# A change to a kernel

A Trainium2 kernel in raw Bass. Each change is traced through the code before it is run; then its result is given, and at the end why.

## The inputs

The reference program's inputs, by name, type and shape:

~~~text
x: float32 [12500, 64]
src: int32 [400000]
dst: int32 [400000]
edge_attr_32: float32 [400000, 32]
L0_gnn_W1: float32 [96, 64]
L0_gnn_b1: float32 [64]
L0_gnn_g1: float32 [64]
L0_gnn_be1: float32 [64]
L0_gnn_W2: float32 [64, 64]
L0_gnn_b2: float32 [64]
L0_gnn_Wu: float32 [128, 64]
L0_gnn_bu: float32 [64]
L0_gnn_gn: float32 [64]
L0_gnn_bn: float32 [64]
L1_gnn_W1: float32 [64, 256]
L1_gnn_b1: float32 [256]
L1_gnn_W2: float32 [256, 64]
L1_gnn_b2: float32 [64]
~~~

## The kernel

This version passes the check below. Parts that the changes do not touch are left out, as marked.

~~~python
import concourse.bass as bass
from concourse import mybir
from contextlib import ExitStack
def build_gnn(nc, x, src, dst, src_rows, dst_rows, dst_heads, head_cols, edge_quads, W1, b1, g1, be1, W2, b2, Wu, bu, gn, bn, M1, c1, M2, c2, out):
    f32, bf16, i32, i16 = mybir.dt.float32, mybir.dt.bfloat16, mybir.dt.int32, mybir.dt.int16
    ALU = mybir.AluOpType
    ACT = mybir.ActivationFunctionType
    X = mybir.AxisListType.X
    EPS = 1e-5
    N, F = x.shape
    ED = W1.shape[0] - F
    BLOCKS, BC = src.shape[1], src.shape[2]
    EB = 128 * BC
    UN = 4
    ROUNDS = -(-BLOCKS // UN)
    WIN = 40
# ... lines 17 to 19 left out
    TP = max(t for t in range(1, 129) if N % t == 0)
    T = N // TP
    Q = 4
    CH = 20 if T % 20 == 0 else Q
    CHUNKS = T // CH
    BQ = CH // Q
# ... lines 26 to 30 left out
    NT = -(-N // 128)
    TILES = 79
    T0 = NT - TILES
    GB = 78
# ... lines 35 to 46 stand in the diff
    with ctx:
        def sb(name, shape, dt=f32):
            return ctx.enter_context(nc.sbuf_tensor(name, shape, dt))
        def region(name, size):
            left = [sb(name, [128, size // 4]), 0]
            def view(shape, dt=f32):
                count = 1
                for n in shape[1:]:
                    count *= n
                words = (count * (2 if dt == bf16 else 4) + 3) // 4
                part = left[0][0:shape[0], left[1]:left[1] + words]
                left[1] += words
                assert left[1] <= size // 4, (name, left[1] * 4, size)
                if dt != f32:
                    part = part.bitcast(dt)[:, 0:count]
                if len(shape) > 2:
                    names = "abcd"[:len(shape) - 1]
                    part = part.rearrange(f"p ({' '.join(names)}) -> p {' '.join(names)}",
                                          **{k: n for k, n in zip(names[:-1], shape[1:-1])})
                return part
            def again(keep=0):
                left[1] = keep // 4
            return view, again
        def sem(name):
# ... lines 71 to 76 stand in the diff
        cT = sb("cT", [128, N + GW])
        src_all = sb("src_all", [128, BLOCKS, BC], i16)
        rel_all = sb("rel_all", [128, BLOCKS, BC], bf16)
        base_int = sb("base_int", [1, BLOCKS], i32)
        flag = sb("flag", [1, 1], i32)
        worst = sb("worst", [128, 8])
# ... lines 83 to 88 stand in the diff
        identb = sb("identb", [128, 128], bf16)
        off_i = sb("off_i", [128, NT], i32)
# ... lines 91 to 96 left out
        wu = sb("wu", [128, F])
# ... lines 98 to 104 left out
        rows = sb("rows", [1, 4, F])
        gb = sb("gb", [128, 2, F])
        ones = sb("ones", [1, 128])
        ident = sb("ident", [128, 128])
# ... lines 109 to 112 left out
        stat = sb("stat", [TP, 4, CH])
# ... lines 114 to 118 left out
        XB = T * F * 4
        UPD = XB + 5 * CH * F * 4 + 2 * Q * TP * 4
        SETUP = UPD + Q * F * 4
        room = max(SETUP + 4 * (COLS + 1) + 2 * COLS + 2 + 3 * 4 * KP + 1024, XB + 3 * HS * Q * TP * 4,
                   UPD + Q * F * 4 + GW * T * 2)
        view, again = region("node_buffers", room)
        xs = view([TP, T, F])
        xc = view([TP, CH, F])
        sqc = view([TP, CH, F])
        prow = view([TP, CH, F])
# ... lines 129 to 137 stand in the diff
        iol_i = view([128, 256], i32)
        ioh_i = view([128, 4 * T], i32)
        again(XB)
# ... lines 141 to 145 left out
        PAIR_SLOTS = 4
# ... lines 147 to 152 left out
        again(XB)
        HB = 3
        hid = view([128, HB, HS, Q * TP])
        feat = view([128, 2, Q * TP])
        again()
        cnt = [None] + [view([128, GW * T], bf16) for _ in range(2)]
# ... lines 159 to 166 stand in the diff
        part_i = view([128, KP], i32)
        part_f = view([128, KP])
# ... lines 169 to 171 left out
        again(SETUP)
# ... lines 173 to 176 left out
        view, again = region("edge_buffers", max(3 * F * T * 2, 3 * 4 * BLOCKS * BC + 1024))
        dst_all = view([128, BLOCKS, BC], i32)
        heads = view([128, BLOCKS, BC], i32)
# ... lines 180 to 195 left out
        hparts = view([TP, T, 3, F], bf16)
        ps = ctx.enter_context(nc.psum_tensor("ps", [128, 8, 512], f32))
        zp, tp, mp, ag = ([ps[:, 2 * k + i, :] for i in range(2)] for k in range(4))
        x_t = x.rearrange("(t p) f -> p t f", p=TP)
        out_t = out.rearrange("(t p) f -> p t f", p=TP)
        ptab_t = ptab.rearrange("(t p) f -> p t f", p=TP)
        xtab_t = xtab.rearrange("(t p) f -> p t f", p=TP)
        htab_t = htab.rearrange("(t p) f -> p t f", p=TP)
        def bcast(a, n):
            return a.unsqueeze(2).broadcast_to([a.shape[0], a.shape[1], n])
        def per_tile(a, n):
            return a.unsqueeze(1).broadcast_to([a.shape[0], n, a.shape[1]])
        NORM = 15
        def wait(eng, semaphore, value):
            if not isinstance(value, int) or value > 0:
                eng.wait_ge(semaphore, value)
# ... lines 212 to 222 left out
        RSTD = 12
        def rstd_step(v, k, total, y, t, result=None):
            if k == 0:
                return v.tensor_scalar(total, total, 1.0 / F, EPS, ALU.mult, ALU.add)
            if k == 1:
                return v.tensor_scalar(t.bitcast(i32), total.bitcast(i32), 1, None, ALU.logical_shift_right)
            if k == 2:
                return v.tensor_scalar(y.bitcast(i32), t.bitcast(i32), -1.0, float(0x5F3759DF), ALU.mult, ALU.add)
            if k % 3 == 0:
                return v.scalar_tensor_tensor(t, y, -0.5, y, ALU.mult, ALU.mult)
            if k % 3 == 1:
                return v.tensor_tensor(t, t, total, ALU.mult)
            return v.scalar_tensor_tensor(y if result is None or k + 1 < RSTD else result, t, 1.5, y, ALU.add, ALU.mult)
        def rstd(v, total, y, t, step, base):
            for k in range(RSTD):
                if k:
                    v.wait_ge(step, base + k)
                rstd_step(v, k, total, y, t).then_inc(step, 1)
            v.wait_ge(step, base + RSTD)
# ... lines 242 to 253 left out
        s_base = sem("block_bases_ready")
        s_test = sem("test_steps")
# ... lines 256 to 263 left out
        s_iota = sem("iota_ready")
# ... lines 265 to 267 left out
        s_wt = sem("worst_transposed")
# ... lines 269 to 283 left out
        with nc.Block() as block:
            @block.sync
            def _(sp):
# ... lines 287 to 337 left out
                sp.wait_ge(s_pst, 16 * CHUNKS)
                sp.wait_ge(s_pz, 16)
            @block.gpsimd
            def _(pool):
                pool.iota(iot[:, :], [[1, 128]], base=0, channel_multiplier=-1).then_inc(s_iota, 1)
                pool.iota(wint[:, :], [[1, WIN]], base=0, channel_multiplier=0).then_inc(s_iota, 1)
                pool.iota(number_i[:, :], [[0, 1]], base=0, channel_multiplier=1).then_inc(s_iota, 1)
                pool.iota(iol_i[:, :].rearrange("p (k e) -> p k e", e=2), [[1, 128], [0, 2]], base=0,
                          channel_multiplier=0).then_inc(s_iota, 1)
                pool.iota(ioh_i[:, 0:2 * T].rearrange("p (k e) -> p k e", e=2), [[1, T], [0, 2]], base=1,
# ... lines 348 to 353 stand in the diff
                    if k == 0:
                        pool.wait_ge(s_pl, 16 * g + 16)
                        pool.wait_ge(s_pz, 16)
                        return pool.tensor_copy(source, part_i[:, :])
                    if k == 1:
                        return pool.tensor_scalar(part_f[:, :], source, 1.0 / TP, -(TP - 1) / 2 / TP, ALU.mult, ALU.add)
# ... lines 360 to 380 left out
            def _(v):
# ... lines 382 to 384 left out
                v.memset(ones[:, :], 1.0).then_inc(s_const, 1)
                v.memset(hpad[:, :, 0:F], 0.0).then_inc(s_const, 1)
# ... lines 387 to 393 stand in the diff
                v.tensor_copy(winf[:, :], wint[:, :]).then_inc(s_const, 1)
                v.tensor_copy(iol[:, :, :].rearrange("p k e -> p (k e)"), iol_i[:, :]).then_inc(s_const, 1)
                v.tensor_copy(ioh[:, :, :].rearrange("p k e -> p (k e)"), ioh_i[:, :]).then_inc(s_const, 1)
                v.tensor_scalar(shift[:, :], number_i[:, :], 64.0, float(T + 1), ALU.is_ge, ALU.mult).then_inc(s_const, 1)
                def chunk(g):
                    v.wait_ge(s_x[g], 16)
                    xg = xs[:, g * CH:(g + 1) * CH, :]
                    v.tensor_reduce(stat[:, 0, :], xg, X, ALU.add).then_inc(s_norm, 1)
                    wait(v, s_norm, NORM * g + 1)
                    v.tensor_scalar(stat[:, 1, :], stat[:, 0, :], 1.0 / F, None, ALU.mult).then_inc(s_norm, 1)
# ... lines 404 to 435 left out
                def offsets():
                    v.wait_ge(s_dst, 16)
                    v.wait_ge(s_head, 16)
                    v.tensor_tensor(relc[:, :], columns_of(dst_all), columns_of(heads), ALU.subtract).then_inc(s_relc, 1)
                    v.wait_ge(s_relc, 1)
                    v.tensor_reduce(worst[:, 1:2], relc[:, :], X, ALU.max).then_inc(s_test, 1)
                def bases():
                    v.tensor_copy(base_int[:, :], heads[0:1, :, 0]).then_inc(s_base, 1)
                    v.tensor_tensor(rel_all[:, :, :], dst_all[:, :, :], bcast(heads[:, :, 0], BC),
# ... lines 445 to 451 stand in the diff
                    v.wait_ge(s_headk, 16)
                    v.tensor_copy(key_cnt[:, :], zp[1][0:125, 0:HEAD * KC]).then_inc(s_hk, 1)
                    for w in range(HEAD):
                        v.tensor_scalar(node[:, w, :], head_k[:, :], float(w), None, ALU.add).then_inc(s_hk, 1)
                    v.wait_ge(s_hk, 1 + HEAD)
                    v.tensor_scalar(node_hi[:, :, :], node[:, :, :], 1.0 / 128, -63.5 / 128, ALU.mult, ALU.add).then_inc(s_hk, 1)
                    v.wait_ge(s_hk, 2 + HEAD)
                    v.tensor_scalar(node_hi[:, :, :], node_hi[:, :, :], float(3 << 22), float(3 << 22),
                                    ALU.add, ALU.subtract).then_inc(s_hk, 1)
# ... lines 461 to 501 left out
                v.tensor_reduce(worst[:, 4:5], deg[:, :], X, ALU.max).then_inc(s_test, 1)
                v.wait_ge(s_tot, 1)
# ... lines 504 to 519 stand in the diff
            @block.scalar
            def _(a):
                def square(g):
                    wait(a, s_cen, 2 * g + 1)
                    a.activation(sqc[:, :, :], xc[:, :, :], ACT.Square).then_inc(s_sqd, 1)
                def relu(g):
                    wait(a, s_cen, 2 * g + 2)
                    wait(a, s_tr, BQ * g)
                    a.activation(hpad[:, :, F:2 * F], xc[:, :, :], ACT.Relu).then_inc(s_pad, 1)
# ... lines 529 to 559 left out
            def _(pe):
# ... lines 561 to 587 left out
                def chunk(g):
                    wait(pe, s_pad, g + 1)
                    turn(g, 0)
                    for q in range(BQ):
# ... lines 592 to 597 left out
                        for t in range(Q):
                            mm = pe.matmul(mp[q % 2][0:TP, t * F:(t + 1) * F], cols[F:2 * F, q % 2, t * TP:(t + 1) * TP],
# ... lines 600 to 606 left out
                for i in range(4 + BQ, HEAD * KC // HQ):
# ... lines 608 to 610 left out
                pe.matmul(ag[1][:, 0:NT], tri[:, :], deg[:, :], start=True, stop=False)
                pe.matmul(zp[0][:, 0:2 * F], ones[:, :], rows[:, 2:4, :].rearrange("o k f -> o (k f)"),
# ... lines 613 to 620 stand in the diff
                in_offset=bass.IndirectOffsetOnAxis(ap=idx[:, half, j, c:c + 1], axis=0)).then_inc(done, 16)
        def gather(pool, table, half, j, done):
            for c in range(BC):
                gather_column(pool, table, half, j, c, done)
        def edge_products(pe, j, o=None):
            o = zp[0] if o is None else o
            for k in range(QUADS):
                mm = pe.matmul(o[:, k * 4 * F:(k + 1) * 4 * F], ea[:, j, k, :], w1e[:, :], start=True, stop=True)
            return mm
        def transposes(pe, j, o=None):
            o = tp[0] if o is None else o
            for k in range(PAIRS):
                mm = pe.transpose(o[:, k * 128:(k + 1) * 128],
# ... lines 634 to 653 left out
        def one_hot(v, j, rel, of=None):
# ... lines 655 to 678 left out
        DB = 2 * UN
# ... lines 680 to 692 left out
        def flagged(eng):
            return eng.value_load(flag[0:1, 0:1], min_val=0, max_val=1)
# ... lines 695 to 706 left out
        g_mt = sem("l0_messages_by_feature")
# ... lines 708 to 711 left out
        g_even = sem("l0_even_sums_added")
        g_add = sem("l0_sums_added")
# ... lines 714 to 735 left out
        NORMED, TURN, HID, SECOND, FEAT, BACK, MSG, HOT, WSUM, WADD = 6, 8, 9, 10, 11, 12, 13, 12, 14, 15
        EARLY = 1
        AHEAD = 4
        def units_at(e, j, lag):
            at = e * DB + j - lag
            return range(units_before(at), units_before(at + 1))
        def tile_at(e, j, lag):
            at = e * DB + j - lag
            return tile_step.index(at) if at in tile_step else None
        def whole_round(e, j, back):
# ... lines 746 to 751 stand in the diff
                def step(e, j):
                    s, n = lagged(e, j, 0)
                    if there(n):
                        wait(sp, g_ep, n - UN + 1)
                        load_edges(sp, n, s, g_ea[s])
                    for u in units_at(e, j, STORE):
# ... lines 758 to 763 stand in the diff
                        sp.wait_ge(c_st[k], 16 * sum(u % STAGES == k for u in range(UNITS)))
            @block.gpsimd
            def _(pool):
# ... lines 767 to 785 left out
            def _(pe):
# ... lines 787 to 811 left out
                def step(e, j):
# ... lines 813 to 830 left out
                    if there(n):
                        wait(pe, g_mt, n + 1)
                        wait(pe, g_msg, n)
                        back_transposes(pe, (j - BACK) % 2).then_inc(g_bt, 1)
                    for u in units[1:2]:
                        pairs(u, 0)
                    s, n = lagged(e, j, SECOND)
                    if there(n):
                        wait(pe, g_h, n + 1)
                        wait(pe, g_mt, n)
                        second_products(pe, s).then_inc(g_m, 1)
                    for u in units[1:2]:
                        pairs(u, 1)
# ... lines 844 to 849 stand in the diff
                    rounds(step, WSUM)
            @block.scalar
            def _(a):
                def squares(e, j):
                    half, q = whole_round(e, j, 1)
                    if in_rounds(q):
                        wait(a, g_z, min(q * UN + UN, BLOCKS) if isinstance(q, int) else q * UN + UN)
                        wait(a, g_red, q)
                        a.activation(sq[:, :, :, :].rearrange("p j c f -> p (j c f)"),
                                     zb[:, half, :, :, :].rearrange("p j c f -> p (j c f)"), ACT.Square).then_inc(g_sq, 1)
# ... lines 860 to 871 left out
                def step(e, j):
# ... lines 873 to 891 left out
                    if there(n):
                        wait(a, g_m, n + 1)
                        wait(a, g_bt, n + 1 - 2)
                        messages_by_feature(a, (j - FEAT) % 2).then_inc(g_mt, 1)
                    for u in units[1:2]:
                        staged(u, 0)
                        staged(u, 1)
# ... lines 899 to 904 stand in the diff
                    rounds(step, MSG)
            @block.vector
            def _(v):
                def squares_summed(e, j):
                    _, q = whole_round(e, j, 1)
                    if in_rounds(q):
                        wait(v, g_sq, q + 1)
                        wait(v, g_n, q * UN)
                        v.tensor_reduce(st[:, 0, :], sq[:, :, :, :].rearrange("p j c f -> p (j c) f"), X,
                                        ALU.add).then_inc(g_red, 1)
                def chain(e, j, k):
                    _, q = whole_round(e, j, 1)
# ... lines 917 to 959 left out
                def count_hots(u):
                    b, at = u // GPS, slice(u % GPS * GP, (u % GPS + 1) * GP)
# ... lines 962 to 967 left out
                def step(e, j):
# ... lines 969 to 971 left out
                        mask(b)
# ... lines 973 to 978 stand in the diff
                        z_ready(e, j)
# ... lines 980 to 995 left out
                        normalised(e, j)
# ... lines 997 to 1002 stand in the diff
                    v.tensor_copy(high_numbers, ioh[:, :, 0]).then_inc(g_num, 1)
                    rounds(step, WADD)
        def general(layer, table):
# ... lines 1006 to 1101 left out
            with nc.Block() as block:
                @block.sync
                def _(sp):
                    with sp.If(flagged(sp) != 0):
                        sync(sp)
                @block.gpsimd
                def _(pool):
                    with pool.If(flagged(pool) != 0):
                        gpsimd(pool)
                @block.tensor
                def _(pe):
                    with pe.If(flagged(pe) != 0):
                        tensor(pe)
                @block.scalar
                def _(a):
                    with a.If(flagged(a) != 0):
                        scalar(a)
                @block.vector
                def _(v):
# ... lines 1121 to 1143 stand in the diff
        u_dst = sem("gathered_targets_loaded")
# ... lines 1145 to 1301 stand in the diff
        k_oh = sem("l1_one_hot_ready")
        k_sum = sem("l1_window_summed")
# ... lines 1304 to 1318 left out
            def _(pool):
                with pool.If(flagged(pool) == 0):
                    for n in range(GB):
                        wait(pool, k_idx, n + 1)
                        wait(pool, k_sum, n - UN + 1)
                        wait_alone(pool, "gpsimd")
                        gather(pool, htab, 0, n % UN, g_gat[n % UN])
            @block.sync
            def _(sp):
                with sp.If(flagged(sp) == 0):
                    for d in range(1, TILES):
                        wait(sp, d_sum, d - 2)
                        load_counts(sp, d)
            @block.scalar
            def _(a):
                def index(n):
                    wait(a, k_sum, n - UN + 1)
                    indices(a, n, 0, n % UN).then_inc(k_idx, 1)
                def raw_sums(d):
                    wait(a, d_sum, d + 1)
                    wait(a, d_turn, d)
                    a.activation(raw[:, :], wide[d % 2], ACT.Copy).then_inc(d_raw, 1)
                with a.If(flagged(a) == 0):
                    for n in range(UN):
                        index(n)
                    for d in range(TILES):
                        raw_sums(d)
                        if d + UN < GB:
                            index(d + UN)
# ... lines 1348 to 1460 left out
            def _(a):
                def relu(b):
                    wait(a, e_p, b + 1 - HB)
                    for h in range(HS):
                        wait(a, e_h, HS * b + h + 1)
                        a.activation(hid[:, b % HB, h, :], hp[b % 2][h], ACT.Relu, bias=c1col[:, h:h + 1]).then_inc(e_r, 1)
                def features(b):
                    wait(a, e_p, b + 1)
                    wait(a, e_o, b - 1)
                    a.activation(feat[:, b % 2, :], byf[b % 2], ACT.Identity, bias=c2col[:, :]).then_inc(e_f, 1)
                relu(0)
                for b in range(BATCHES):
                    if b + 1 < BATCHES:
                        relu(b + 1)
                    features(b)
            @block.vector
            def _(v):
                def up(b):
                    v.tensor_copy(cT[F:2 * F, nodes(b)], cT[0:F, nodes(b)]).then_inc(e_up, 1)
                def result(b):
                    xb = xs[:, b * Q:(b + 1) * Q, :]
                    wait(v, e_ld[b * Q // CH], 16)
                    wait(v, e_o, b + 1)
                    v.tensor_tensor(xb, xb, op[b % 2].rearrange("p (t f) -> p t f", t=Q), ALU.add).then_inc(e_x, 1)
                up(0)
                v.tensor_tensor(twin[:, :], ident[:, 0:F], ident[:, F:2 * F], ALU.add).then_inc(e_two, 1)
                up(1)
                for b in range(BATCHES):
                    if b + 2 < BATCHES:
                        up(b + 2)
                    result(b)
            @block.sync
            def _(sp):
                for g in range(CHUNKS):
                    sp.dma_start(xs[:, g * CH:(g + 1) * CH, :], xtab_t[:, g * CH:(g + 1) * CH, :]).then_inc(e_ld[g], 16)
                for b in range(BATCHES):
                    wait(sp, e_x, b + 1)
                    sp.dma_start(out_t[:, b * Q:(b + 1) * Q, :], xs[:, b * Q:(b + 1) * Q, :]).then_inc(e_st, 16)
                sp.wait_ge(e_st, 16 * BATCHES)
# ... lines 1500 to 1532 left out
~~~

## The check

Each version is built for the chip and then run in the instruction-level simulator with its race detector on. The run must end, and the outputs must be finite and agree with the reference within bounds. A version can fail by a data race, a semaphore race, a deadlock, NaN or inf, wrong values, a read of memory that it has not written, or a refusal by the build. The simulator fills memory that was never written with NaN and refuses most reads of bytes that still belong to an earlier tile.

## Change 1, to the kernel above

~~~diff
--- before.py
+++ after.py
@@ -35,12 +35,16 @@
     RATE = (13, 8)
     HEAD = 8
     HQ = 20
+    UC = 10
+    PARTS = T // UC
+    FIRST_FREE = [45 + 39 * k for k in range(PARTS - 1)]
     KC = COLS // 125
     KP = COLS // CHUNKS
     GP = 8
     GPS = 64 // GP
     GW = 128
     assert EB == 8 * 128 and COLS == 125 * KC and (HEAD * KC) % HQ == 0 and COLS % CHUNKS == 0 and GB <= BLOCKS and GB % 2 == 0
+    assert T % UC == 0 and UC % 2 == 0 and FIRST_FREE[-1] < BLOCKS
     assert CHUNKS == BQ and NT <= 98 and 4 * T <= 512 and (BLOCKS - 1) * BC < COLS <= BLOCKS * BC
     assert BC % 4 == 0 and T % CH == 0 and CH % Q == 0 and F == 64 and ED == 32 and TP * Q <= 512
     ctx = ExitStack()
@@ -71,6 +75,7 @@
             return ctx.enter_context(nc.semaphore(name))
         ptab = nc.dram_tensor("layer0_rows", (N, F), f32, kind="Internal").ap()
         htab = nc.dram_tensor("layer1_rows", (N, F), f32, kind="Internal").ap()
+        hptab = nc.dram_tensor("layer1_parts", (TP, T, 3 * F), bf16, kind="Internal").ap()
         xtab = nc.dram_tensor("residual_rows", (N, F), f32, kind="Internal").ap()
         ktab = nc.dram_tensor("source_keys", (E + SLOTS,), f32, kind="Internal").ap()
         ctab = nc.dram_tensor("stored_counts", (TILES, 128, GW * T), bf16, kind="Internal").ap()
@@ -83,6 +88,8 @@
         worst_row = sb("worst_row", [1, 1])
         number_i = sb("number_i", [128, 1], i32)
         shift = sb("shift", [128, 1])
+        limits = sb("limits", [128, PARTS - 1], i32)
+        ahead = sb("ahead", [128, PARTS - 1])
         one_col = sb("one_col", [128, 1], bf16)
         iol = sb("iol", [128, 128, 2], bf16)
         ioh = sb("ioh", [128, 2 * T, 2], bf16)
@@ -129,9 +136,6 @@
         cols = view([128, 2, Q * TP])
         hpad = view([TP, CH, 2 * F])
         b1q = view([1, Q, F])
-        again(XB + 3 * CH * F * 4 + 2 * Q * TP * 4)
-        upd = view([TP, CH, F])
-        rest = view([TP, CH, F])
         again(XB)
         iot = view([128, 128], i32)
         wint = view([128, WIN], i32)
@@ -159,8 +163,15 @@
         raw = view([128, 3 * F])
         again(room - GW * T * 2)
         cnt[0] = view([128, GW * T], bf16)
-        again(UPD)
-        buq = view([1, Q, F])
+        again()
+        xu = view([TP, UC, F])
+        upd = view([TP, UC, F])
+        xuc = view([TP, UC, F])
+        xsq = view([TP, UC, F])
+        hrow = view([TP, UC, F])
+        rest = view([TP, UC, F])
+        staged_parts = view([TP, UC, 3, F], bf16)
+        buq = view([1, UC // 2, F])
         again(SETUP)
         dst_n1 = view([128, COLS + 1], i32)
         relc = view([128, COLS], bf16)
@@ -348,6 +359,7 @@
                           channel_multiplier=0).then_inc(s_iota, 1)
                 pool.iota(ioh_i[:, 2 * T:4 * T].rearrange("p (k e) -> p k e", e=2), [[1, T], [0, 2]], base=T + 2,
                           channel_multiplier=0).then_inc(s_iota, 1)
+                pool.iota(limits[:, :], [[UC * TP, PARTS - 1]], base=UC * TP, channel_multiplier=0).then_inc(s_iota, 1)
                 pool.memset(part_f[:, :], 0.0).then_inc(s_key, 1)
                 def key_step(g, k):
                     source = part_i[:, :].bitcast(f32)
@@ -387,7 +399,7 @@
                 v.memset(cT[:, N:N + GW], 0.0).then_inc(s_const, 1)
                 v.memset(onesm[:, :], 1.0).then_inc(s_const, 1)
                 v.memset(one_col[:, :], 1.0).then_inc(s_const, 1)
-                v.wait_ge(s_iota, 6)
+                v.wait_ge(s_iota, 7)
                 v.tensor_scalar(ident[:, :], iot[:, :], 0.0, None, ALU.is_equal).then_inc(s_const, 1)
                 v.tensor_scalar(identb[:, :], iot[:, :], 0.0, None, ALU.is_equal).then_inc(s_const, 1)
                 v.tensor_scalar(tri[:, :], iot[:, :], 0.0, None, ALU.is_gt).then_inc(s_const, 1)
@@ -445,7 +457,10 @@
                                     ALU.subtract).then_inc(s_base, 1)
                     v.tensor_scalar(worst[:, 2:3], heads[:, GB, 0:1], -1.0, float(T0 * 128),
                                     ALU.mult, ALU.add).then_inc(s_test, 1)
-                    v.wait_ge(s_base, 2)
+                    v.tensor_tensor(ahead[:, :], limits[:, :], heads[:, FIRST_FREE[0]:FIRST_FREE[-1] + 1:39, 0],
+                                    ALU.subtract).then_inc(s_base, 1)
+                    v.wait_ge(s_base, 3)
+                    v.tensor_reduce(worst[:, 5:6], ahead[:, :], X, ALU.max).then_inc(s_test, 1)
                     v.tensor_reduce(worst[:, 3:4], columns_of(rel_all[:, :, :]), X, ALU.max).then_inc(s_test, 1)
                 def column_keys():
                     v.wait_ge(s_cnt, HEAD)
@@ -504,16 +519,16 @@
                 v.tensor_copy(tcol[0:NT, :], zp[1][0:NT, 0:1]).then_inc(s_deg, 1)
                 v.wait_ge(s_deg, 2)
                 v.tensor_scalar(carry[:, :], tri[0:NT, 0:NT], tcol[0:NT, :], None, ALU.mult).then_inc(s_deg, 1)
-                v.wait_ge(s_test, 6)
+                v.wait_ge(s_test, 7)
                 for k, least in ((1, HEAD), (3, WIN), (4, SLOTS + 1)):
                     v.tensor_scalar(worst[:, k:k + 1], worst[:, k:k + 1], 1.0 - least, None, ALU.add).then_inc(s_test, 1)
-                v.wait_ge(s_test, 9)
-                v.tensor_reduce(worst[:, 5:6], worst[:, 0:5], X, ALU.max).then_inc(s_test, 1)
+                v.wait_ge(s_test, 10)
+                v.tensor_reduce(worst[:, 6:7], worst[:, 0:6], X, ALU.max).then_inc(s_test, 1)
                 v.wait_ge(s_tot, 2)
                 v.tensor_copy(off_i[:, :], ag[1][:, 0:NT]).then_inc(s_deg, 1)
                 v.wait_ge(s_wt, 1)
                 v.tensor_reduce(worst_row[:, :], ag[0][0:1, 0:128], X, ALU.max).then_inc(s_test, 1)
-                v.wait_ge(s_test, 11)
+                v.wait_ge(s_test, 12)
                 v.tensor_scalar(flag[:, :], worst_row[:, :], 0.0, None, ALU.is_gt).then_inc(s_test, 1)
                 v.wait_ge(s_bp, 1)
                 v.tensor_copy(gb[:, :, :], zp[0][:, 0:2 * F].rearrange("p (k f) -> p k f", k=2)).then_inc(s_dstep, 1)
@@ -613,8 +628,8 @@
                           start=True, stop=True).then_inc(s_bp, 1)
                 pe.wait_ge(s_deg, 3)
                 pe.matmul(ag[1][:, 0:NT], onesm[0:NT, :], carry[:, :], start=False, stop=True).then_inc(s_tot, 1)
-                pe.wait_ge(s_test, 10)
-                pe.transpose(ag[0][0:1, 0:128], worst[:, 5:6], ident[:, :]).then_inc(s_wt, 1)
+                pe.wait_ge(s_test, 11)
+                pe.transpose(ag[0][0:1, 0:128], worst[:, 6:7], ident[:, :]).then_inc(s_wt, 1)
         def gather_column(pool, table, half, j, c, done):
             pool.indirect_dma_start(
                 out=gat[:, j, c, :], out_offset=None, in_=table[:, :],
@@ -746,6 +761,158 @@
             return (j // UN - back) % 2, 2 * e + j // UN - back
         def in_rounds(q):
             return not isinstance(q, int) or 0 <= q < ROUNDS
+        u_bias = sem("update_bias_repeated")
+        u_ld = sem("update_x_loaded")
+        u_u = sem("update_products")
+        u_s = sem("update_ready")
+        u_v = sem("update_vector_steps")
+        u_c = sem("update_centred")
+        u_q = sem("update_squared")
+        u_h = sem("layer1_h_ready")
+        u_hi = sem("h_high_part")
+        u_left = sem("h_rest")
+        u_mid = sem("h_middle_part")
+        u_low = sem("h_low_part")
+        u_x = sem("residual_steps")
+        u_st = sem("layer1_rows_stored")
+        u_xst = sem("residual_stored")
+        u_pst = sem("layer1_parts_stored")
+        u_t = sem("layer1_transposed")
+        u_cp = sem("layer1_columns_copied")
+        HALF_U = UC // 2
+        PAIRS_U = [range(0, 3), range(3, HALF_U)]
+        upd_bank = ps[:, 6, 96:512]
+        UPDATE_PIECES = 26
+        BEGIN = [FIRST_FREE[k] + WADD for k in range(PARTS - 1)]
+        assert BEGIN[-1] + UPDATE_PIECES <= BLOCKS + MSG and 39 > UPDATE_PIECES
+        def rows_at(k):
+            return slice(k * UC, (k + 1) * UC)
+        def parts_at(k):
+            return staged_parts[:, :, :, :] if k < PARTS - 1 else hparts[:, rows_at(k), :, :]
+        def update_at(e, j):
+            at = e * DB + j
+            k = sum(b <= at for b in BEGIN) - 1
+            return k, at - BEGIN[k] if k >= 0 else UPDATE_PIECES
+        def update_sync(sp, k, i):
+            if i == 0:
+                wait(sp, u_xst, 16 * k)
+                sp.dma_start(xu[:, :, :], x_t[:, rows_at(k), :]).then_inc(u_ld, 16)
+            elif i == 14:
+                wait(sp, u_x, 3 * k + 3)
+                sp.dma_start(xtab_t[:, rows_at(k), :], xu[:, :, :]).then_inc(u_xst, 16)
+            elif i == 22:
+                wait(sp, u_h, k + 1)
+                sp.dma_start(htab_t[:, rows_at(k), :], hrow[:, :, :]).then_inc(u_st, 16)
+            elif i == 25 and k < PARTS - 1:
+                wait(sp, u_mid, k + 1)
+                wait(sp, u_low, k + 1)
+                sp.dma_start(hptab[:, rows_at(k), :], staged_parts[:, :, :, :].rearrange("p t k f -> p t (k f)")).then_inc(u_pst, 16)
+        def update_tensor(pe, k, i):
+            if i in (0, 2):
+                half = i // 2
+                if half == 0:
+                    wait(pe, u_cp, 4 * k)
+                wait(pe, u_bias, 1)
+                wait(pe, u_s, 2 * k + half)
+                pe.matmul(upd_bank[0:TP, 0:HALF_U * F], ones[:, 0:TP], buq[:, :, :].rearrange("o t f -> o (t f)"),
+                          start=True, stop=False)
+                for t in range(HALF_U):
+                    at = (k * UC + half * HALF_U + t) * TP
+                    mm = pe.matmul(upd_bank[0:TP, t * F:(t + 1) * F], cT[:, at:at + TP], wu[:, :],
+                                   start=False, stop=(t == HALF_U - 1))
+                mm.then_inc(u_u, 1)
+            elif i in (22, 24):
+                half = (i - 22) // 2
+                wait(pe, u_h, k + 1)
+                wait(pe, u_s, 2 * k + 2)
+                wait(pe, u_cp, 4 * k + 2 * half)
+                for m, q in enumerate(PAIRS_U[half]):
+                    two = hrow[:, 2 * q:2 * q + 2, :].rearrange("p o f -> p (o f)")
+                    mm = pe.transpose(upd_bank[:, m * TP:(m + 1) * TP], two, ident[0:TP, 0:TP])
+                mm.then_inc(u_t, 1)
+        def update_scalar(a, k, i):
+            if i in (1, 3):
+                half = i // 2
+                wait(a, u_u, 2 * k + half + 1)
+                wait(a, u_c, 2 * k)
+                a.activation(upd[:, half * HALF_U:(half + 1) * HALF_U, :],
+                             upd_bank[0:TP, 0:HALF_U * F].rearrange("p (t f) -> p t f", f=F), ACT.Silu).then_inc(u_s, 1)
+            elif i in (6, 16):
+                wait(a, u_c, 2 * k + i // 10 + 1)
+                a.activation(xsq[:, :, :], xuc[:, :, :], ACT.Square).then_inc(u_q, 1)
+            elif i == 21:
+                wait(a, u_v, k * (2 * NORM + 2) + 2 * NORM + 2)
+                wait(a, u_st, 16 * k)
+                wait(a, u_t, 2 * k)
+                wait(a, u_left, k)
+                wait(a, u_pst, 16 * k)
+                a.activation(hrow[:, :, :], xuc[:, :, :], ACT.Relu).then_inc(u_h, 1)
+                wait(a, u_h, k + 1)
+                a.activation(parts_at(k)[:, :, 0, :], hrow[:, :, :], ACT.Copy).then_inc(u_hi, 1)
+            elif i in (23, 25):
+                half = (i - 23) // 2
+                if half == 0:
+                    wait(a, u_left, k + 1)
+                    a.activation(parts_at(k)[:, :, 1, :], rest[:, :, :], ACT.Copy).then_inc(u_mid, 1)
+                wait(a, u_t, 2 * k + half + 1)
+                pairs = PAIRS_U[half]
+                first = (k * UC + 2 * pairs[0]) * TP
+                to = cT[0:F, first:first + 2 * len(pairs) * TP].rearrange("f (m o n) -> f m o n", o=2, n=TP)
+                for o in range(2):
+                    a.activation(to[:, :, o, :], upd_bank[o * F:(o + 1) * F, 0:len(pairs) * TP].rearrange("f (m n) -> f m n", n=TP),
+                                 ACT.Copy).then_inc(u_cp, 1)
+        def update_vector(v, k, i):
+            first, second = k * (2 * NORM + 2), k * (2 * NORM + 2) + NORM + 1
+            base = first if i < 14 else second
+            at = i if i < 14 else i - 10
+            of = upd if i < 14 else xu
+            def root(lo, hi):
+                for m in range(lo, hi):
+                    wait(v, u_v, base + 3 + m)
+                    rstd_step(v, m, stat[:, 2, 0:UC], stat[:, 3, 0:UC], stat[:, 0, 0:UC]).then_inc(u_v, 1)
+            if i == 22:
+                wait(v, u_hi, k + 1)
+                wait(v, u_mid, k)
+                wait(v, u_low, k)
+                v.tensor_tensor(rest[:, :, :], hrow[:, :, :], parts_at(k)[:, :, 0, :], ALU.subtract).then_inc(u_left, 1)
+            elif i == 24:
+                wait(v, u_left, k + 1)
+                wait(v, u_mid, k + 1)
+                v.tensor_tensor(parts_at(k)[:, :, 2, :], rest[:, :, :], parts_at(k)[:, :, 1, :], ALU.subtract).then_inc(u_low, 1)
+            elif i == 11:
+                wait(v, u_v, second)
+                v.tensor_tensor(xuc[:, :, :], xuc[:, :, :], per_tile(gb[0:TP, 0, :], UC), ALU.mult).then_inc(u_x, 1)
+            elif i == 12:
+                wait(v, u_x, 3 * k + 1)
+                v.tensor_tensor(xuc[:, :, :], xuc[:, :, :], per_tile(gb[0:TP, 1, :], UC), ALU.add).then_inc(u_x, 1)
+            elif i == 13:
+                wait(v, u_ld, 16 * k + 16)
+                wait(v, u_x, 3 * k + 2)
+                v.tensor_tensor(xu[:, :, :], xu[:, :, :], xuc[:, :, :], ALU.add).then_inc(u_x, 1)
+            elif at == 4:
+                if i == 4:
+                    wait(v, u_s, 2 * k + 2)
+                else:
+                    wait(v, u_x, 3 * k + 3)
+                v.tensor_reduce(stat[:, 0, 0:UC], of[:, :, :], X, ALU.add).then_inc(u_v, 1)
+            elif at == 5:
+                wait(v, u_v, base + 1)
+                v.tensor_scalar(stat[:, 1, 0:UC], stat[:, 0, 0:UC], 1.0 / F, None, ALU.mult).then_inc(u_v, 1)
+                wait(v, u_v, base + 2)
+                wait(v, u_h, k)
+                v.tensor_tensor(xuc[:, :, :], of[:, :, :], bcast(stat[:, 1, 0:UC], F), ALU.subtract).then_inc(u_c, 1)
+            elif at == 7:
+                wait(v, u_q, 2 * k + (i > 14) + 1)
+                v.tensor_reduce(stat[:, 2, 0:UC], xsq[:, :, :], X, ALU.add).then_inc(u_v, 1)
+                root(0, 4)
+            elif at == 8:
+                root(4, 8)
+            elif at == 9:
+                root(8, RSTD)
+            elif at == 10:
+                wait(v, u_v, base + NORM)
+                wait(v, u_c, 2 * k + (i > 14) + 1)
+                v.tensor_tensor(xuc[:, :, :], xuc[:, :, :], bcast(stat[:, 3, 0:UC], F), ALU.mult).then_inc(u_v, 1)
         with nc.Block() as block:
             @block.sync
             def _(sp):
@@ -758,6 +925,9 @@
                         at = u % GPS * 2 * GP * T
                         wait(sp, c_copy, 2 * u + 2)
                         sp.dma_start(ctab[u // GPS, :, at:at + 2 * GP * T], stage[:, u % STAGES, :]).then_inc(c_st[u % STAGES], 16)
+                    k, i = update_at(e, j)
+                    if i < UPDATE_PIECES:
+                        update_sync(sp, k, i)
                 with sp.If(flagged(sp) == 0):
                     rounds(step, STORE + 3)
                     for k in range(STAGES):
@@ -844,6 +1014,11 @@
                     b = tile_at(e, j, KEYS_TURN)
                     if b is not None:
                         turn_keys(b)
+                    k, i = update_at(e, j)
+                    if i < UPDATE_PIECES:
+                        if i == 0:
+                            wait(pe, g_add, FIRST_FREE[k])
+                        update_tensor(pe, k, i)
                 with pe.If(flagged(pe) == 0):
                     for j in range(EARLY):
                         edges(0, j)
@@ -899,6 +1074,9 @@
                     b = tile_at(e, j, KEYS_TURN)
                     if b is not None:
                         copy_keys(b)
+                    k, i = update_at(e, j)
+                    if i < UPDATE_PIECES:
+                        update_scalar(a, k, i)
                 with a.If(flagged(a) == 0):
                     for q in range(2):
                         indices_of_round(a, q, q).then_inc(g_idx, 1)
@@ -973,6 +1151,9 @@
                     for u in units_at(e, j, HOTS):
                         wait(v, g_num, 3)
                         count_hots(u)
+                    k, i = update_at(e, j)
+                    if i < UPDATE_PIECES:
+                        update_vector(v, k, i)
                 def layer_step(e, j):
                     s = j % UN
                     if s != 2:
@@ -997,6 +1178,7 @@
                     else:
                         hots(e, j)
                         sums_added(e, j)
+                v.tensor_copy(buq[:, :, :], per_tile(rows[:, 1, :], HALF_U)).then_inc(u_bias, 1)
                 with v.If(flagged(v) == 0):
                     v.tensor_copy(numbers, winf[:, :]).then_inc(g_num, 1)
                     v.tensor_copy(low_numbers, iol[:, :, 0]).then_inc(g_num, 1)
@@ -1121,23 +1303,6 @@
                     with v.If(flagged(v) != 0):
                         vector(v)
         general(0, ptab)
-        u_u = sem("update_products")
-        u_s = sem("update_ready")
-        u_v = sem("update_vector_steps")
-        u_c = sem("update_centred")
-        u_q = sem("update_squared")
-        u_h = sem("layer1_h_ready")
-        u_hi = sem("h_high_part")
-        u_left = sem("h_rest")
-        u_mid = sem("h_middle_part")
-        u_low = sem("h_low_part")
-        u_x = sem("residual_steps")
-        u_st = sem("layer1_rows_stored")
-        u_xst = sem("residual_stored")
-        u_t = sem("layer1_transposed")
-        u_cp = sem("layer1_columns_copied")
-        def parts_of(g):
-            return hparts[:, g * CH:(g + 1) * CH, :, :]
         d_load = [sem(f"counts_loaded{s}") for s in range(3)]
         def load_counts(sp, d):
             sp.dma_start(cnt[d % 3], ctab[d, :, :]).then_inc(d_load[d % 3], 16)
@@ -1145,157 +1310,59 @@
         u_far = sem("targets_of_tiles_marked")
         rooms = [gat[:, :, :, :].rearrange("p j c f -> p (j c f)"), one_hots[:, :]]
         far = [t[:, 1024:1024 + GB // 2 * BC] for t in rooms]
+        u_back = sem("layer1_parts_back")
         with nc.Block() as block:
-            @block.gpsimd
-            def _(pool):
-                def low_part(g):
-                    wait(pool, u_left, g + 1)
-                    wait(pool, u_mid, g + 1)
-                    pool.tensor_tensor(parts_of(g)[:, :, 2, :], rest[:, :, :], parts_of(g)[:, :, 1, :],
-                                       ALU.subtract).then_inc(u_low, 1)
-                for g in range(CHUNKS):
-                    if g > 1:
-                        low_part(g - 2)
-                low_part(CHUNKS - 2)
-                low_part(CHUNKS - 1)
             @block.tensor
             def _(pe):
-                def update(g):
-                    for q in range(BQ):
-                        wait(pe, u_far, 1)
-                        wait(pe, u_s, BQ * g + max(q - 1, 0))
-                        pe.matmul(mp[q % 2][0:TP, 0:Q * F], ones[:, 0:TP], buq[:, :, :].rearrange("o t f -> o (t f)"),
-                                  start=True, stop=False)
-                        for t in range(Q):
-                            at = (g * CH + q * Q + t) * TP
-                            mm = pe.matmul(mp[q % 2][0:TP, t * F:(t + 1) * F], cT[:, at:at + TP], wu[:, :],
-                                           start=False, stop=(t == Q - 1))
-                        mm.then_inc(u_u, 1)
-                def turn_rows(g):
-                    wait(pe, u_h, g + 1)
-                    for q in range(BQ):
-                        wait(pe, u_cp, 2 * (BQ * g + max(q - 1, 0)))
-                        for k in range(Q // 2):
-                            two = prow[:, q * Q + 2 * k:q * Q + 2 * k + 2, :].rearrange("p o f -> p (o f)")
-                            mm = pe.transpose(tp[q % 2][:, k * TP:(k + 1) * TP], two, ident[0:TP, 0:TP])
-                        mm.then_inc(u_t, 1)
-                update(0)
-                for g in range(CHUNKS):
-                    if g + 1 < CHUNKS:
-                        update(g + 1)
-                    turn_rows(g)
+                with pe.If(flagged(pe) != 0):
+                    for k in range(PARTS - 1):
+                        for i in range(UPDATE_PIECES):
+                            update_tensor(pe, k, i)
+                for i in range(UPDATE_PIECES):
+                    update_tensor(pe, PARTS - 1, i)
             @block.scalar
             def _(a):
-                def silu(g, batches):
-                    for q in batches:
-                        wait(a, u_u, BQ * g + q + 1)
-                        wait(a, u_c, 2 * g - 1)
-                        a.activation(upd[:, q * Q:(q + 1) * Q, :],
-                                     mp[q % 2][0:TP, 0:Q * F].rearrange("p (t f) -> p t f", t=Q),
-                                     ACT.Silu).then_inc(u_s, 1)
-                def square(g, k):
-                    wait(a, u_c, 2 * g + k + 1)
-                    a.activation(sqc[:, :, :], xc[:, :, :], ACT.Square).then_inc(u_q, 1)
-                def high_part(g):
-                    wait(a, u_v, g * (2 * NORM + 2) + 2 * NORM + 2)
-                    wait(a, u_st, 16 * g)
-                    wait(a, u_t, BQ * g)
-                    wait(a, u_left, g)
-                    a.activation(prow[:, :, :], xc[:, :, :], ACT.Relu).then_inc(u_h, 1)
-                    wait(a, u_h, g + 1)
-                    a.activation(parts_of(g)[:, :, 0, :], prow[:, :, :], ACT.Copy).then_inc(u_hi, 1)
-                def copy_rows(g):
-                    for q in range(BQ):
-                        wait(a, u_t, BQ * g + q + 1)
-                        to = cT[0:F, g * (CH * TP) + q * Q * TP:g * (CH * TP) + (q + 1) * Q * TP].rearrange(
-                            "f (k o n) -> f k o n", o=2, n=TP)
-                        for o in range(2):
-                            a.activation(to[:, :, o, :], tp[q % 2][o * F:(o + 1) * F, 0:Q // 2 * TP].rearrange(
-                                "f (k n) -> f k n", n=TP), ACT.Copy).then_inc(u_cp, 1)
-                def middle_part(g):
-                    wait(a, u_left, g + 1)
-                    a.activation(parts_of(g)[:, :, 1, :], rest[:, :, :], ACT.Copy).then_inc(u_mid, 1)
-                silu(0, range(BQ))
-                square(0, 0)
-                for g in range(CHUNKS):
-                    if g + 1 < CHUNKS:
-                        silu(g + 1, range(2))
-                    square(g, 1)
-                    if g + 1 < CHUNKS:
-                        silu(g + 1, range(2, BQ))
-                    if g > 0:
-                        middle_part(g - 1)
-                    high_part(g)
-                    if g + 1 < CHUNKS:
-                        square(g + 1, 0)
-                    copy_rows(g)
-                middle_part(CHUNKS - 1)
+                with a.If(flagged(a) != 0):
+                    for k in range(PARTS - 1):
+                        for i in range(UPDATE_PIECES):
+                            update_scalar(a, k, i)
+                for i in range(UPDATE_PIECES):
+                    update_scalar(a, PARTS - 1, i)
             @block.vector
             def _(v):
-                def mean_of(of, base):
-                    v.tensor_reduce(stat[:, 0, :], of, X, ALU.add).then_inc(u_v, 1)
-                    v.wait_ge(u_v, base + 1)
-                    v.tensor_scalar(stat[:, 1, :], stat[:, 0, :], 1.0 / F, None, ALU.mult).then_inc(u_v, 1)
-                    v.wait_ge(u_v, base + 2)
-                def scale(base, g, k):
-                    v.wait_ge(u_q, 2 * g + k + 1)
-                    v.tensor_reduce(stat[:, 2, :], sqc[:, :, :], X, ALU.add).then_inc(u_v, 1)
-                    v.wait_ge(u_v, base + 3)
-                    rstd(v, stat[:, 2, :], stat[:, 3, :], stat[:, 0, :], u_v, base + 3)
-                    v.wait_ge(u_c, 2 * g + k + 1)
-                    v.tensor_tensor(xc[:, :, :], xc[:, :, :], bcast(stat[:, 3, :], F), ALU.mult).then_inc(u_v, 1)
-                def without_high(g):
-                    wait(v, u_hi, g + 1)
-                    wait(v, u_mid, g)
-                    wait(v, u_low, g)
-                    v.tensor_tensor(rest[:, :, :], prow[:, :, :], parts_of(g)[:, :, 0, :], ALU.subtract).then_inc(u_left, 1)
-                def chunk(g):
-                    first, second = g * (2 * NORM + 2), g * (2 * NORM + 2) + NORM + 1
-                    xg = xs[:, g * CH:(g + 1) * CH, :]
-                    wait(v, u_s, BQ * g + BQ)
-                    mean_of(upd[:, :, :], first)
-                    wait(v, u_h, g)
-                    v.tensor_tensor(xc[:, :, :], upd[:, :, :], bcast(stat[:, 1, :], F), ALU.subtract).then_inc(u_c, 1)
-                    if g > 0:
-                        without_high(g - 1)
-                    scale(first, g, 0)
-                    wait(v, u_v, second)
-                    v.tensor_tensor(xc[:, :, :], xc[:, :, :], per_tile(gb[0:TP, 0, :], CH), ALU.mult).then_inc(u_x, 1)
-                    wait(v, u_x, 3 * g + 1)
-                    v.tensor_tensor(xc[:, :, :], xc[:, :, :], per_tile(gb[0:TP, 1, :], CH), ALU.add).then_inc(u_x, 1)
-                    wait(v, u_x, 3 * g + 2)
-                    v.tensor_tensor(xg, xg, xc[:, :, :], ALU.add).then_inc(u_x, 1)
-                    wait(v, u_x, 3 * g + 3)
-                    mean_of(xg, second)
-                    v.tensor_tensor(xc[:, :, :], xg, bcast(stat[:, 1, :], F), ALU.subtract).then_inc(u_c, 1)
-                    scale(second, g, 1)
-                v.tensor_copy(buq[:, :, :], per_tile(rows[:, 1, :], Q)).then_inc(u_far, 1)
+                with v.If(flagged(v) != 0):
+                    for k in range(PARTS - 1):
+                        for i in range(UPDATE_PIECES):
+                            update_vector(v, k, i)
+                for i in range(UPDATE_PIECES):
+                    update_vector(v, PARTS - 1, i)
                 v.wait_ge(u_dst, 32)
                 for k in range(2):
                     v.tensor_scalar(far[k], far[k].bitcast(i32), float(T0 * 128), float(WIN), ALU.is_ge, ALU.mult).then_inc(u_far, 1)
                 for k in range(2):
                     rel = rel_all[:, k * (GB // 2):(k + 1) * (GB // 2), :]
-                    v.wait_ge(u_far, k + 2)
+                    v.wait_ge(u_far, k + 1)
                     v.tensor_tensor(rel, rel, far[k].rearrange("p (n c) -> p n c", c=BC), ALU.add).then_inc(u_far, 1)
-                for g in range(CHUNKS):
-                    chunk(g)
-                without_high(CHUNKS - 1)
             @block.sync
             def _(sp):
-                with sp.If(flagged(sp) == 0):
-                    load_counts(sp, 0)
+                with sp.If(flagged(sp) != 0):
+                    for k in range(PARTS - 1):
+                        for i in range(UPDATE_PIECES):
+                            update_sync(sp, k, i)
+                update_sync(sp, PARTS - 1, 0)
+                sp.wait_ge(u_pst, 16 * (PARTS - 1))
+                early = slice(0, (PARTS - 1) * UC)
+                sp.dma_start(hparts[:, early, :, :].rearrange("p t k f -> p t (k f)"), hptab[:, early, :]).then_inc(u_back, 16)
                 for k in range(2):
                     sp.dma_start(far[k].bitcast(i32).rearrange("p (n c) -> p n c", c=BC),
                                  dst[:, k * (GB // 2):(k + 1) * (GB // 2), :]).then_inc(u_dst, 16)
-                def chunk(g):
-                    wait(sp, u_x, 3 * g + 3)
-                    sp.dma_start(xtab_t[:, g * CH:(g + 1) * CH, :], xs[:, g * CH:(g + 1) * CH, :]).then_inc(u_xst, 16)
-                    wait(sp, u_h, g + 1)
-                    sp.dma_start(htab_t[:, g * CH:(g + 1) * CH, :], prow[:, :, :]).then_inc(u_st, 16)
-                for g in range(CHUNKS):
-                    chunk(g)
-                sp.wait_ge(u_st, 16 * CHUNKS)
-                sp.wait_ge(u_xst, 16 * CHUNKS)
+                with sp.If(flagged(sp) == 0):
+                    load_counts(sp, 0)
+                for i in range(1, UPDATE_PIECES):
+                    update_sync(sp, PARTS - 1, i)
+                sp.wait_ge(u_st, 16 * PARTS)
+                sp.wait_ge(u_xst, 16 * PARTS)
+                sp.wait_ge(u_back, 16)
                 with sp.If(flagged(sp) == 0):
                     sp.wait_ge(d_load[0], 16)
         k_idx = sem("l1_index_ready")
~~~

### Trace

1. Hunks in order.
- Constants `UC`, `PARTS`, `FIRST_FREE` and an assert.
- DRAM table `hptab`; SBUF `limits`, `ahead`.
- Old `upd`, `rest`, `buq` go; the new `xu` to `buq` sit at offset 0 of `node_buffers`.
- A seventh iota, with `s_iota` wait 6 to 7.
- `ahead`, a third `s_base`, `worst[:, 5:6]`; `s_test` counts up by one; the maximum moves to column 6.
- Semaphores `u_*`, `upd_bank = ps[:, 6, 96:512]`, and the functions `update_*`.
- Calls in the layer 0 steps of sync, PE, ACT and Vector; the `buq` copy before `v.If`.
- The old update block is replaced by part `PARTS - 1` plus a flagged fallback, the reload of `hparts`, and `u_far` lowered by one.

2. Sizes. The asserts (`NT <= 98`, `COLS == 125 * KC`, `4 * T <= 512`) fit N = 12500, TP = 125, T = 100, CH = 20, BQ = 5; these are inferred. PARTS = 10 and `FIRST_FREE` = 45, 84, ..., 357. The slice `45:358:39` has 9 entries and `limits` has 9 columns: 1250, ..., 11250. Shapes agree.

3. Space. Six tiles of 10·64·4 = 2560 bytes make 15360; `staged_parts` adds 3840, to 19200; `buq` adds 5·64·4 = 1280, to 20480. XB is 25600, so all of it lies under the old `xs`. The other layer 0 views shown start at XB, though lines 147 to 152 are left out. `cnt[0]` starts at room − 25600, at least 56224, so `load_counts(sp, 0)` in the update block is clear of the new tiles. `cnt[1]` does overlay them, but is loaded in a later block.

4. Who needs `xs` between setup and the final block? Formerly the update. Now `xu` is reloaded from `x_t`, and the final block reloads `xs` from `xtab_t`. Each part stores its rows to `xtab`, and `u_xst` is waited to 160.

5. Flag counts. Iotas: six plus one, and Vector waits 7 before any use of `limits`. `s_test`: 7, three adjustments to 10, the maximum 11, the row 12. PE waits 11 and reads `worst[:, 6:7]`. `worst[:, 5:6]` waits for `s_base` 3 and is inside `worst[:, 0:6]`. A positive `limit − head` raises the flag. Other waits on these semaphores in left-out lines cannot be seen; a lower threshold would still hold in the order of Vector's completions.

6. Does part k read cT columns still being summed? For k = 0, BEGIN = 45 + 15 = 60 and PE does `wait(pe, g_add, FIRST_FREE[k])`, which is 45. Blocks 0 to 44 are added; block 45 starts at or above node 1250 by the flag, while the part reads columns 0 to 1249. The block 44 addition sits at step 44 + WADD = 59, before step 60. For k = 8: 357, BEGIN 372, last piece 397, while the windows start at 11250 or above. The exact increments of `g_add` are in left-out lines; the printed name and lag fit one per block.

7. PE and ACT on `upd_bank`. k = 0: piece 0 needs `u_s` 0 and `u_cp` 0; ACT piece 1 needs `u_u` 1; piece 2 needs `u_s` 1; ACT piece 3 needs `u_u` 2. Piece 22 needs `u_s` 2 and `u_cp` 0; ACT piece 23 gives two `u_cp`; piece 24 needs 2; ACT piece 25 brings it to 4. Part 1 piece 0 needs 4. Widths are 320 and 3·125 = 375, inside 416 columns. PE and ACT are ordered on these columns.

8. Is bank 6 shared with window sums? The offset 96 suggests columns below it are used. The Trainium skill (PSUM) says `first_mm` clears the whole bank's bits in its quadrants, so an open group there would lose its partial sum. The update is placed at the end of PE's step, and the lines do not show a group left open across steps. Vector may read a window sum in bank 6 while PE writes `upd_bank`; the skill says to guard by bank × quadrant. No printed wait on PE covers pieces 2, 22 and 24 against `g_add`. Which bank each sum uses, and whether such a pair overlaps, is in left-out lines. This stays open as the main risk.

9. Vector counts. First phase: pieces 4 and 5 give `u_v` 2, piece 7 gives one plus four root steps, pieces 8 and 9 the other eight, making 15; piece 10 makes 16 = NORM + 1. Second phase: 14, 15, 17, 18, 19, 20 map to 4, 5, 7, 8, 9, 10 and reach 32. Root step m waits `base + 3 + m`, so each step sees its predecessor. Piece 21 maps to 11, but the branch tests `i == 11`, so nothing strays. ACT piece 21 waits 32k + 32. For k = 9 that is 320.

10. Reuse of `xuc`, `xsq`, `upd`, `stat`. `xuc` at piece 5 waits `u_h` k. `xsq` is rewritten after `u_c` 2k + 2, issued after Vector waited for `u_v` of the second phase, so the earlier reduce is done. `upd` for part 1 waits `u_c` 2. The `stat` columns follow `u_s`, which ACT gives after it waited for the full 32.

11. Could the load of `xu` for part k+1 overtake the second mean's reads? It waits only `u_xst` 16(k+1). But sync piece 22 of part k waited `u_h` k+1, which follows the 32nd `u_v` and so both reads. Closed.

12. `hrow` and the parts. Relu waits `u_st`, `u_t` 2k, `u_left` k and `u_pst` 16k. `rest` waits `u_mid` and `u_low`. The `hptab` store waits `u_mid` and `u_low`; `u_hi` is implied through `u_left`. Every DMA semaphore has one transfer in flight, as the skill on DMA asks.

13. Can the steps lock? Within a part, a piece's waits on other engines' pieces are on lower-numbered ones, among them 1 on 0, 4 on 3, 6 on 5, 7 on 6, 14 on 13, 22 on 21, 23 on 22, 25 on 24. Sync issues the edge load of its step before its update wait, so PE's one-block lead (`EARLY`) is not starved. Is every piece issued? The assert covers BLOCKS + MSG; with 391 blocks 397 is under 404. Sync runs `STORE + 3` and STORE is not printed. It needs only about 7; a missing piece 25 would hang `u_pst` at 128, but nothing printed suggests that.

14. The update block. For k = 9 `parts_at` gives `hparts[:, 90:100]`; the reload writes tiles 0 to 89 after `u_pst` 144. They are disjoint, and `u_back` is waited. `u_far`: far gives 1 and 2, and the rel waits are 1 and 2. `buq` is written in both paths before `v.If`, and PE waits `u_bias`. On the flagged path, whether `general` scratch touches offset 19200 is unseen.

15. Weighing. Counts, offsets, reuse and the table round trip hold. The riskiest new access is the PE write into bank 6 beside window sums; its own columns are closed by `wait(pe, u_s, 2 * k + half)` and `wait(pe, u_cp, 4 * k)`, and the bank question stays with unseen lines. The second risk is the cT read, closed by `wait(pe, g_add, FIRST_FREE[k])` with the new flag term. The forecast is a pass, with a bank conflict as the likeliest failure.

Verdict before the run: it passes the check (chance of passing: 66 in 100).

### Result

The version failed with a data race.

~~~text
PsumBankConflict: PSUM bank conflict (core 0): DVE READ(ps) and the earlier PE WRITE(ps) both use PSUM bank 6, partitions 0-31, and nothing orders them: the earlier instruction is PE instruction #2135 and engine DVE is only synchronized with PE instructions through #2100.
Prior Instruction I-16953 :  PE Matmult out=[dt.float32@ps_set+3424:[[4096, 125], [1, 64]]] in=[dt.float32@wu_set:[[64, 128], [1, 64]], dt.float32@cT_set+500:[[12628, 128], [1, 125]]] start_tensor_calc=False stop_tensor_calc=True tile_size=(128, 128) tile_position=(0, 0)  update:S[update_products]++1
Current Instruction I-44086 : DVE TensorTensor out=[dt.float32@cT_set:R[DVE_tmp_44089][[12628, 64], [1, 40]]] in=[dt.float32@cT_set:R[DVE_tmp_44089][[12628, 64], [1, 40]], dt.float32@ps_set+3072:[[4096, 64], [1, 40]]] op=AluOpType.add  update:S[l0_even_sums_added]++1
~~~

## Trying a fix

Step 8 found this fault. PE #2135 writes `ps_set+3424`, column 352 of bank 6, for `update_products`; DVE's even-sum add reads `ps_set+3072`, knowing PE only through #2100. A repair that keeps the update in bank 6 must order update writes, ACT's reads and window sums both ways.

~~~diff
--- before.py
+++ after.py
@@ -831,6 +831,11 @@
                     mm = pe.transpose(upd_bank[:, m * TP:(m + 1) * TP], two, ident[0:TP, 0:TP])
                 mm.then_inc(u_t, 1)
+        def bank_read(eng, k, i):
+            if i in (0, 2):
+                wait(eng, u_s, 2 * k + i // 2 + 1)
+            elif i in (22, 24):
+                wait(eng, u_cp, 4 * k + i - 20)
         def update_scalar(a, k, i):
-            if i in (1, 3):
+            if i in (0, 2):
                 half = i // 2
                 wait(a, u_u, 2 * k + half + 1)
@@ -850,6 +855,6 @@
                 wait(a, u_h, k + 1)
                 a.activation(parts_at(k)[:, :, 0, :], hrow[:, :, :], ACT.Copy).then_inc(u_hi, 1)
-            elif i in (23, 25):
-                half = (i - 23) // 2
+            elif i in (22, 24):
+                half = (i - 22) // 2
                 if half == 0:
                     wait(a, u_left, k + 1)
@@ -1017,7 +1022,8 @@
                     k, i = update_at(e, j)
                     if i < UPDATE_PIECES:
-                        if i == 0:
-                            wait(pe, g_add, FIRST_FREE[k])
+                        if i in (0, 2, 22, 24):
+                            wait(pe, g_add, FIRST_FREE[k] + i + 1)
                         update_tensor(pe, k, i)
+                        bank_read(pe, k, i)
                 with pe.If(flagged(pe) == 0):
                     for j in range(EARLY):
@@ -1155,4 +1161,5 @@
                     if i < UPDATE_PIECES:
                         update_vector(v, k, i)
+                        bank_read(v, k, i)
                 def layer_step(e, j):
                     s = j % UN
~~~

PE now waits for the add of its own step before each bank 6 piece; ACT reads in that same step, and PE and Vector go on only after `u_s` or `u_cp`. Vector issues `rest` before its wait, so ACT's `u_left` wait is met. The risks are a cycle through left-out waits, a different rate of `g_add`, or another user of bank 6. A pass is likelier than not. Chance of passing: 74 in 100.

The patched version deadlocked.

~~~text
DeadlockException: Deadlock detected!
simulate(): machine quiescent with 15 timeline(s) still parked — deadlock:
  Core 0: SP waits for ACT, ACT waits for SP.
  The program has branches, so an instruction said to be still to come may never run.
  Core 0: SP is stuck at I-2010 (DMACopy, kernel.py:805): layer1_h_ready (Sem193) is 0 and must be >= 1. ACT I-35172 (Activation, kernel.py:854) would add 1, but comes 3 instructions after I-35167, where ACT is stuck; 18 more instructions would add to it.
  Core 0: ACT is stuck at I-35167 (Activation, kernel.py:1046): stored_counts_written2 (Sem184) is 448 and must be >= 464. SP I-2014 (DMACopy, kernel.py:932) would add 16, but comes 2 instructions after I-2010, where SP is stuck; 129 more instructions would add to it.
  Core 0: PE is stuck at I-17977 (Matmult, kernel.py:975): stored_counts_sta
~~~

### A second try, on top of the first

No bank conflict shows before this stop; a deadlock of the original change that it hid now does. At piece 22 SP waits for `u_h` 1, ACT's piece 21. Three ACT instructions earlier ACT waits for `stored_counts_written2` 464; 28 stores gave 448, and SP's next one comes two instructions after its own wait. So SP's stores likely belong to a later step than the ACT step whose room they free, here by two, and SP's `update_at(e, j)` places its wait only one step behind ACT. The repair lets SP issue those stores first, by placing its pieces later. Shifting all of them by 4 also moves pieces 14 and 25, which have the same slip, and keeps their order. The message is cut in PE's line.

~~~diff
--- before.py
+++ after.py
@@ -931,5 +931,5 @@
                         wait(sp, c_copy, 2 * u + 2)
                         sp.dma_start(ctab[u // GPS, :, at:at + 2 * GP * T], stage[:, u % STAGES, :]).then_inc(c_st[u % STAGES], 16)
-                    k, i = update_at(e, j)
+                    k, i = update_at(e, j - 4)
                     if i < UPDATE_PIECES:
                         update_sync(sp, k, i)
~~~

SP's wait on ACT piece 21 now stands at step 26 of a part, so the stores of steps 22 to 26 go first. The load of `xu` comes at step 4, before Vector's piece 13, and piece 25 at step 29, before the next part at 39. The last piece falls at 401, which needs `STORE` of about 8; the seen lag makes that likely. A hidden race elsewhere is the other risk. Chance of passing: 73 in 100.

The patched version passed the check.

The pass confirms both patches together: PE, ACT and Vector are ordered on bank 6, and SP's shift breaks the cycle. It cures both faults and gives up overlap; it was not run on a chip. The distance 4 rests on left-out `STORE` and was not varied, and the `g_add` counts rest on left-out increments. Pieces 14 and 25 also stand one step behind the piece they wait for, but only piece 22 is shown to lock: SP had passed part 0's piece 14 when it stuck. The assert on `BEGIN[-1]` should cover SP's shifted end.

## Why change 1 failed

The PSUM page and the message give the first rule: engines are kept apart by bank and quadrant, so disjoint columns do not help. On a chip an overlap raises `PSUM_COLLISION` and the read is mostly wrong. Before the change the update ran in a later block, apart from layer 0's sums, and SP's loop did not wait on update work. The second rule: an in-order engine must issue what its peer needs to reach an increment before it waits for that increment.

The trace in hindsight. Step 8 found the right place and then let it go: "This stays open as the main risk". It also listed only "pieces 2, 22 and 24" as uncovered, while the reported write is piece 0. The `g_add` wait covers blocks 0 to 44 only, and by the printed lags `WSUM` and `WADD` the sum of block 46 and its addition likely fall at steps 60 and 61.

Printed evidence pointed to the bank. `ag` is banks 6 and 7, the slice spares the first 96 columns, and no printed `u_*` wait involves Vector's sum reads. The lines of the addition are left out, so its bank was an inference, but a strong one.

Step 7 closed with "PE and ACT are ordered on these columns", which tests columns and one reader, whereas the rule is per bank and quadrant for every engine. Step 15 then ranked a pass above a conflict that no printed wait excluded.

Step 13 compared update pieces with each other and with the edge load. It did not ask which stores SP still owed ACT when SP waited at piece 22, although SP's step prints those stores in the same queue. How far they lag is left out, so the risk could be named but not counted.

Step 12 also said that every DMA semaphore has one transfer in flight, but `u_dst` has two. That is harmless here, since Vector waits for the full 32.

To carry over. When new PE work is interleaved into a running loop and placed in unused columns of a PSUM bank, list every engine that reads or writes that bank in the same quadrants, the reader of the new results included, and find what orders each access against those of the other engines. For each new wait put into an engine's queue, also list what that engine still owes the one it waits for.
